# A change to a kernel

A Trainium2 kernel in Tile. Each change is traced through the code before it is run; then its result is given, and at the end why.

## The inputs

The reference program's inputs, by name, type and shape:

~~~text
L0_attn_x: float32 [8, 512, 512]
L0_attn_W_in: float32 [2048, 512]
L0_attn_conv_w: float32 [1024, 1, 4]
L0_attn_conv_b: float32 [1024]
L0_attn_W_x: float32 [33, 1024]
L0_attn_A_log: float32 [1024, 16]
L0_attn_dt_bias: float32 [1024]
L0_attn_out_W: float32 [512, 1024]
L0_attn_D: float32 [1024]
L0_ffn_ln1_w: float32 [512]
L0_ffn_ln2_w: float32 [512]
L0_ffn_Wq: float32 [512, 512]
L0_ffn_Wk: float32 [512, 512]
L0_ffn_Wv: float32 [512, 512]
L0_ffn_Wo: float32 [512, 512]
L0_ffn_A: float32 [512, 16]
L0_ffn_B: float32 [16, 2048]
L0_ffn_W_in_base: float32 [2048, 512]
L0_ffn_W_up_base: float32 [2048, 512]
L0_ffn_W_down: float32 [512, 2048]
~~~

## The kernel

This version passes the check below.

~~~python
import math
from contextlib import ExitStack
import concourse.bass as bass
import concourse.tile as tile
from concourse import mybir
from concourse._compat import with_exitstack
from concourse.bass import ts
from concourse.masks import make_identity
F32 = mybir.dt.float32
AF = mybir.ActivationFunctionType
ALU = mybir.AluOpType
AX = mybir.AxisListType
PSUM = bass.MemoryType.PSUM
DRAM = bass.MemoryType.DRAM
P = 128
NB = 8
S = 512
DM = 512
KT = DM // P
TT = S // P
DI = 1024
ND = DI // P
NS = 16
NH = 16
HD = DM // NH
HG = NH * HD // P
NF = 2048 // P
R = 16
LN_EPS = 1e-5
RMS_EPS = 1e-6
MOD_SCALE = 0.1
MASKED = -1e30
QD = 32
@with_exitstack
def mamba_gated_ffn_kernel(
    ctx: ExitStack,
    tc: tile.TileContext,
    x: bass.AP,
    w_in: bass.AP,
    conv_w: bass.AP,
    conv_b: bass.AP,
    w_x: bass.AP,
    a_log: bass.AP,
    dt_bias: bass.AP,
    out_w: bass.AP,
    d_skip: bass.AP,
    ln1_w: bass.AP,
    ln2_w: bass.AP,
    w_q: bass.AP,
    w_k: bass.AP,
    w_v: bass.AP,
    w_o: bass.AP,
    lora_a: bass.AP,
    lora_b: bass.AP,
    w_ffn: bass.AP,
    out: bass.AP,
):
    nc = tc.nc
    const = ctx.enter_context(tc.tile_pool(name="const", bufs=1))
    dram = ctx.enter_context(tc.tile_pool(name="scratch", bufs=1, space=DRAM))
    scr_x = [dram.tile([P, 2 * KT, S], F32, tag=f"scr_x{b}", name=f"scr_x{b}") for b in range(NB)]
    scr_m = [dram.tile([R, S], F32, tag=f"scr_m{b}", name=f"scr_m{b}") for b in range(NB)]
    scr_p = [dram.tile([2 * NS + 1, S], F32, tag=f"scr_p{b}", name=f"scr_p{b}") for b in range(NB)]
    scr_c = [dram.tile([DI, S], F32, tag=f"scr_c{b}", name=f"scr_c{b}") for b in range(NB)]
    scr_a = dram.tile([NS, DI], F32, tag="scr_a", name="scr_a")
    ident = const.tile([P, P], F32, tag="ident", name="ident")
    make_identity(nc, ident)
    stats = const.tile([P, NB, TT, 2], F32, tag="stats", name="stats")
    with ExitStack() as c1:
        wp = c1.enter_context(tc.tile_pool(name="a_w", bufs=1))
        row = c1.enter_context(tc.tile_pool(name="a_row", bufs=8))
        big = c1.enter_context(tc.tile_pool(name="a_big", bufs=2))
        sm = c1.enter_context(tc.tile_pool(name="a_small", bufs=4))
        pp = c1.enter_context(tc.tile_pool(name="a_p", bufs=8))
        ps_s = c1.enter_context(tc.tile_pool(name="a_ps_s", bufs=2, space=PSUM))
        ps_mm = c1.enter_context(tc.tile_pool(name="a_ps_mm", bufs=2, space=PSUM))
        ps_o = c1.enter_context(tc.tile_pool(name="a_ps_o", bufs=1, space=PSUM))
        xts = {}
        def load_x(b):
            xts[b] = []
            for tt in range(TT):
                xt = row.tile([P, DM], F32, tag="xt", name=f"xt_{b}_{tt}")
                nc.sync.dma_start(xt, x[b, ts(tt, P), :])
                xts[b].append(xt)
        load_x(0)
        ln1 = wp.tile([P, KT], F32, tag="ln1", name="ln1")
        nc.gpsimd.dma_start(ln1, ln1_w)
        ln2 = wp.tile([P, KT], F32, tag="ln2", name="ln2")
        nc.gpsimd.dma_start(ln2, ln2_w)
        a_sb = wp.tile([P, KT, R], F32, tag="a_sb", name="a_sb")
        nc.gpsimd.dma_start(a_sb, lora_a)
        wq = wp.tile([P, HG, KT, P], F32, tag="wq", name="wq")
        wk = wp.tile([P, HG, KT, P], F32, tag="wk", name="wk")
        wv = wp.tile([P, KT, DM], F32, tag="wv", name="wv")
        wo = wp.tile([P, KT, DM], F32, tag="wo", name="wo")
        nc.sync.dma_start(wv, w_v)
        nc.sync.dma_start(wq, w_q)
        nc.sync.dma_start(wk, w_k)
        nc.sync.dma_start(wo, w_o)
        eps_ln = wp.tile([P, 1], F32, tag="eps_ln", name="eps_ln")
        nc.vector.memset(eps_ln, LN_EPS)
        eps_rms = wp.tile([P, 1], F32, tag="eps_rms", name="eps_rms")
        nc.vector.memset(eps_rms, RMS_EPS)
        mask = wp.tile([P, P], F32, tag="mask", name="mask")
        nc.gpsimd.memset(mask, 0.0)
        nc.gpsimd.affine_select(
            out=mask, in_=mask, pattern=[[-1, P]], compare_op=ALU.is_ge,
            fill=MASKED, base=0, channel_multiplier=1,
        )
        woa = wp.tile([P, HG, R], F32, tag="woa", name="woa")
        for hg in range(HG):
            ps = ps_mm.tile([P, 512], F32, tag="mm", name=f"ps_woa_{hg}")
            for jt in range(KT):
                nc.tensor.matmul(
                    ps[:, :R], lhsT=wo[:, jt, ts(hg, P)], rhs=a_sb[:, jt, :],
                    start=(jt == 0), stop=(jt == KT - 1),
                )
            nc.vector.tensor_copy(woa[:, hg, :], ps[:, :R])
        scale = 1.0 / math.sqrt(HD)
        xhT, x1 = {}, {}
        norm, vals, qks, mods, outs = {}, {}, {}, {}, {}
        def normalise(b):
            xt = xts.pop(b)
            mv = sm.tile([P, TT, 2], F32, tag="mv", name=f"mv_{b}")
            for tt in range(TT):
                st = sm.tile([P, nc.vector.BN_STATS_DIM], F32, tag="bn", name=f"bn_{b}_{tt}")
                nc.vector.bn_stats(out=st, in_=xt[tt])
                nc.vector.bn_aggr(out=mv[:, tt, :], in_=st)
            sd = sm.tile([P, TT], F32, tag="sd", name=f"sd_{b}")
            nc.scalar.activation(sd, mv[:, :, 1], AF.Sqrt, bias=eps_ln)
            nc.vector.tensor_copy(stats[:, b, :, 0], mv[:, :, 0])
            nc.vector.reciprocal(stats[:, b, :, 1], sd)
            rstd = stats[:, b, :, 1]
            v2 = sm.tile([P, TT], F32, tag="v2", name=f"v2_{b}")
            nc.vector.tensor_tensor(v2, mv[:, :, 1], rstd, ALU.mult)
            nc.vector.tensor_tensor(v2, v2, rstd, ALU.mult)
            sd2 = sm.tile([P, TT], F32, tag="sd2", name=f"sd2_{b}")
            nc.scalar.activation(sd2, v2, AF.Sqrt, bias=eps_rms)
            rs2 = sm.tile([P, TT], F32, tag="rs2", name=f"rs2_{b}")
            nc.vector.reciprocal(rs2, sd2)
            norm[b] = []
            for tt in range(TT):
                n = row.tile([P, DM], F32, tag="xn", name=f"xn_{b}_{tt}", bufs=5)
                nc.vector.tensor_scalar(
                    n, xt[tt], stats[:, b, tt, 0:1], stats[:, b, tt, 1:2],
                    ALU.subtract, ALU.mult,
                )
                h = row.tile([P, DM], F32, tag="xh", name=f"xh_{b}_{tt}", bufs=5)
                nc.scalar.activation(h, n, AF.Copy, scale=rs2[:, tt : tt + 1])
                norm[b].append((n, h))
            xhT[b] = big.tile([P, 2 * KT, S], F32, tag="xnhT", name=f"xnhT_{b}")
            x1[b] = big.tile([P, KT, S], F32, tag="x1T", name=f"x1T_{b}")
            vals[b] = big.tile([P, TT, DM], F32, tag="v_sb", name=f"v_{b}")
        def turn(b, kt):
            ps = ps_mm.tile([P, 512], F32, tag="mm", name=f"ps_xn_{b}_{kt}")
            for tt in range(TT):
                nc.tensor.transpose(ps[:, ts(tt, P)], norm[b][tt][0][:, ts(kt, P)], ident)
            nc.vector.tensor_copy(xhT[b][:, kt, :], ps)
            ps = ps_mm.tile([P, 512], F32, tag="mm", name=f"ps_xh_{b}_{kt}")
            for tt in range(TT):
                nc.tensor.transpose(ps[:, ts(tt, P)], norm[b][tt][1][:, ts(kt, P)], ident)
            nc.scalar.activation(x1[b][:, kt, :], ps, AF.Copy, scale=ln1[:, kt : kt + 1])
            nc.vector.tensor_scalar(
                xhT[b][:, KT + kt, :], ps, ln2[:, kt : kt + 1], None, ALU.mult
            )
            if kt == KT - 1:
                nc.gpsimd.dma_start(scr_x[b], xhT[b])
        def values(b, tt):
            ps = ps_mm.tile([P, 512], F32, tag="mm", name=f"ps_v_{b}_{tt}")
            for kt in range(KT):
                nc.tensor.matmul(
                    ps, lhsT=x1[b][:, kt, ts(tt, P)], rhs=wv[:, kt, :],
                    start=(kt == 0), stop=(kt == KT - 1),
                )
            nc.scalar.copy(vals[b][:, tt, :], ps)
        def query_key(b, hg, w, nm):
            ps = ps_mm.tile([P, 512], F32, tag="mm", name=f"ps_{nm}_{b}_{hg}")
            for kt in range(KT):
                nc.tensor.matmul(
                    ps, lhsT=w[:, hg, kt, :], rhs=x1[b][:, kt, :],
                    start=(kt == 0), stop=(kt == KT - 1),
                )
            t = pp.tile([P, S], F32, tag=nm, name=f"{nm}_{b}_{hg}", bufs=2)
            if nm == "q":
                nc.scalar.copy(t, ps)
            else:
                nc.vector.tensor_copy(t, ps)
            qks[b, hg, nm] = t
        def probabilities(b, hg, qt, i):
            qT, kT = qks[b, hg, "q"], qks[b, hg, "k"]
            w = (qt + 1) * P
            at = f"{b}_{hg}_{qt}_{i}"
            sc = ps_s.tile([P, 2, 512], F32, tag="s", name=f"s_{at}")
            for n in range(2):
                h = 2 * i + n
                nc.tensor.matmul(
                    sc[:, n, :w], lhsT=qT[ts(h, HD), ts(qt, P)], rhs=kT[ts(h, HD), :w],
                    start=True, stop=True,
                )
            nc.vector.tensor_tensor(
                sc[:, :, qt * P : w], sc[:, :, qt * P : w],
                mask.unsqueeze(1).to_broadcast([P, 2, P]), ALU.add,
            )
            mx = sm.tile([P, 2], F32, tag="mx", name=f"mx_{at}")
            nc.vector.reduce_max(mx, sc[:, :, :w], axis=AX.X)
            nc.vector.tensor_scalar(mx, mx, -scale, None, ALU.mult)
            den = sm.tile([P, 2], F32, tag="den", name=f"den_{at}")
            pr = pp.tile([P, 2, S], F32, tag="p", name=f"p_{at}", bufs=4)
            for n in range(2):
                nc.scalar.activation(
                    pr[:, n, :w], sc[:, n, :w], AF.Exp, bias=mx[:, n : n + 1],
                    scale=scale, accum_out=den[:, n : n + 1],
                )
            nc.vector.reciprocal(den, den)
            for n in range(2):
                nc.vector.tensor_scalar(
                    pr[:, n, :w], pr[:, n, :w], den[:, n : n + 1], None, ALU.mult
                )
            return pr
        def attend(b, hg, qt, i, pr):
            w = (qt + 1) * P
            at = f"{b}_{hg}_{qt}_{i}"
            if (b, hg) not in outs:
                outs[b, hg] = ps_o.tile([P, S], F32, tag="o", name=f"o_ps_{b}_{hg}")
            o_ps = outs[b, hg]
            pts = []
            for n in range(2):
                ps = ps_mm.tile([P, 512], F32, tag="mm", name=f"ps_pt_{at}_{n}")
                for kt in range(qt + 1):
                    nc.tensor.transpose(ps[:, ts(kt, P)], pr[:, n, ts(kt, P)], ident)
                pt = pp.tile([P, S], F32, tag="pt", name=f"pt_{at}_{n}", bufs=6)
                if n == 0:
                    nc.scalar.copy(pt[:, :w], ps[:, :w])
                else:
                    nc.vector.tensor_copy(pt[:, :w], ps[:, :w])
                pts.append(pt)
            for kt in range(qt + 1):
                for n in range(2):
                    h = 2 * i + n
                    nc.tensor.matmul(
                        o_ps[ts(h, HD), ts(qt, P)],
                        lhsT=vals[b][:, kt, hg * P + h * HD : hg * P + (h + 1) * HD],
                        rhs=pts[n][:, ts(kt, P)],
                        start=(kt == 0), stop=(kt == qt),
                    )
            if (qt, i) != (TT - 1, 1):
                return
            if hg == 0:
                mods[b] = ps_o.tile([R, S], F32, tag="mod", name=f"mod_ps_{b}")
            o_sb = pp.tile([P, S], F32, tag="o_sb", name=f"o_{b}_{hg}", bufs=2)
            nc.scalar.copy(o_sb, o_ps)
            nc.tensor.matmul(
                mods[b], lhsT=woa[:, hg, :], rhs=o_sb, start=(hg == 0), stop=(hg == HG - 1)
            )
            if hg == HG - 1:
                modulation(b)
        def modulation(b):
            ha = ps_mm.tile([P, 512], F32, tag="mm", name=f"ps_ha_{b}")
            for kt in range(KT):
                nc.tensor.matmul(
                    ha[:R, :], lhsT=a_sb[:, kt, :], rhs=xhT[b][:, KT + kt, :],
                    start=(kt == 0), stop=(kt == KT - 1),
                )
            th = pp.tile([R, S], F32, tag="mod_t", name=f"mod_t_{b}", bufs=2)
            nc.scalar.activation(th, mods[b], AF.Tanh)
            nc.vector.scalar_tensor_tensor(th, th, MOD_SCALE, ha[:R, :], ALU.mult, ALU.mult)
            nc.gpsimd.dma_start(scr_m[b], th)
        def prepare(b):
            return (
                [lambda: normalise(b)]
                + [lambda kt=kt: turn(b, kt) for kt in range(KT)]
                + [lambda tt=tt: values(b, tt) for tt in range(TT)]
            )
        def project(b, hg):
            query_key(b, hg, wq, "q")
            query_key(b, hg, wk, "k")
        for part in prepare(0):
            part()
        project(0, 0)
        last = None
        for b in range(NB):
            if b + 1 < NB:
                load_x(b + 1)
                parts = prepare(b + 1)
            else:
                parts = []
            for hg in range(HG):
                for qt in range(TT):
                    for i in range(2):
                        pr = probabilities(b, hg, qt, i)
                        if last is not None:
                            attend(*last)
                        last = (b, hg, qt, i, pr)
                        if hg > 0 and parts:
                            parts.pop(0)()
                        if (qt, i) == (2, 0):
                            if hg + 1 < HG:
                                project(b, hg + 1)
                            elif b + 1 < NB:
                                project(b + 1, 0)
        attend(*last)
    wp = ctx.enter_context(tc.tile_pool(name="w", bufs=1))
    wst = ctx.enter_context(tc.tile_pool(name="wst", bufs=2))
    act = ctx.enter_context(tc.tile_pool(name="act", bufs=2))
    xcp = ctx.enter_context(tc.tile_pool(name="xcp", bufs=2 * ND))
    mp = ctx.enter_context(tc.tile_pool(name="mp", bufs=NF))
    scan = ctx.enter_context(tc.tile_pool(name="scan", bufs=9))
    tmp = ctx.enter_context(tc.tile_pool(name="tmp", bufs=2))
    ps_mm = ctx.enter_context(tc.tile_pool(name="ps_mm", bufs=4, space=PSUM))
    ps_y = ctx.enter_context(tc.tile_pool(name="ps_y", bufs=1, space=PSUM))
    ps_a = ctx.enter_context(tc.tile_pool(name="ps_a", bufs=1, space=PSUM))
    def const_tile(shape, name, src):
        t = wp.tile(shape, F32, tag=name, name=name)
        nc.sync.dma_start(t, src)
        return t
    xnt, ht = {}, {}
    def load_xn(b):
        xnt[b] = act.tile([P, KT, S], F32, tag="xnt", name=f"xnt_{b}")
        nc.sync.dma_start(xnt[b], scr_x[b][:, :KT, :])
    def load_h(b):
        ht[b] = act.tile([P, KT, S], F32, tag="ht", name=f"ht_{b}", bufs=1)
        nc.sync.dma_start(ht[b], scr_x[b][:, KT:, :])
        modh[b] = act.tile([2 * QD, S], F32, tag="modh", name=f"modh_{b}", bufs=1)
        for i in range(2):
            nc.sync.dma_start(modh[b][i * QD : i * QD + R, :], scr_m[b])
    xc, gates, mlp, modh, spread, ys = {}, {}, {}, {}, {}, {}
    load_xn(0)
    cw = const_tile([P, ND, 4], "cw", conv_w)
    cb = const_tile([P, ND], "cb", conv_b)
    dsk = const_tile([P, ND], "dsk", d_skip)
    al = scan.tile([P, ND, NS], F32, tag="x", name="al")
    nc.sync.dma_start(al, a_log)
    alt = scan.tile([NS, ND, P], F32, tag="x", name="alt")
    for h in range(2):
        ps = ps_mm.tile([P, 512], F32, tag="mm", name=f"ps_al_{h}")
        for d in range(4):
            nc.tensor.transpose(ps[:NS, ts(d, P)], al[:, 4 * h + d, :], ident)
        nc.vector.tensor_copy(
            alt[:, 4 * h : 4 * h + 4, :], ps[:NS, :].rearrange("n (d p) -> n d p", d=4)
        )
    nc.sync.dma_start(scr_a, alt.rearrange("n d p -> n (d p)"))
    an = wp.tile([P, ND * 4, 4], F32, tag="an", name="an")
    for n in range(NS):
        nc.sync.dma_start(
            an[n * 8 : n * 8 + 8], scr_a[n].rearrange("(g c i) -> c g i", c=8, i=4)
        )
    dtb = const_tile([P, ND], "dtb", dt_bias)
    wx = const_tile([P, ND, 2 * NS + 1], "wx", w_x)
    lob = wp.tile([2 * QD, NF // 2, P], F32, tag="lob", name="lob")
    for i in range(2):
        nc.sync.dma_start(
            lob[i * QD : i * QD + R], lora_b.rearrange("r (f i c) -> i r f c", i=2, c=P)[i]
        )
    nc.vector.tensor_scalar(cw, cw, 0.5, None, ALU.mult)
    nc.vector.tensor_scalar(cb, cb, 0.5, None, ALU.mult)
    nc.scalar.activation(an, an, AF.Exp)
    nc.vector.tensor_scalar(an, an, -1.0, None, ALU.mult)
    ones = wp.tile([P, P], F32, tag="ones", name="ones")
    nc.vector.memset(ones, 1.0)
    dts = wp.tile([P, 1], F32, tag="dts", name="dts")
    nc.vector.reduce_sum(dts, dtb, axis=AX.X)
    ps = ps_mm.tile([P, 512], F32, tag="mm", name="ps_dtb")
    nc.tensor.matmul(ps[:, 0:1], lhsT=ones, rhs=dts, start=True, stop=True)
    mb = wp.tile([P, 1], F32, tag="mb", name="mb")
    nc.vector.tensor_scalar(mb, ps[:, 0:1], 1.0 / DI, None, ALU.mult)
    sel = wp.tile([P, 4, QD], F32, tag="sel", name="sel")
    for i in range(4):
        w = scan.tile([P, NS, QD], F32, tag="x", name=f"sel_{i}")
        nc.gpsimd.memset(w, 0.0)
        nc.gpsimd.affine_select(
            out=w, in_=w, pattern=[[-QD, NS], [-1, QD]], compare_op=ALU.not_equal,
            fill=1.0, base=i, channel_multiplier=4,
        )
        nc.vector.reduce_sum(sel[:, i, :], w.rearrange("p n m -> p m n"), axis=AX.X)
    decay = ps_a.tile([P, 2, S], F32, tag="decay", name="decay")
    nc.vector.memset(decay[:, :, 0:1], 0.0)
    dtb_ps = ps_a.tile([P, S], F32, tag="dtb_ps", name="dtb_ps")
    def in_proj(b, c):
        w = loaded.pop(("win", b, c))
        ps = ps_mm.tile([P, 512], F32, tag="mm", name=f"ps_in_{b}_{c}")
        for kt in range(KT):
            nc.tensor.matmul(
                ps, lhsT=w[:, kt, :], rhs=xnt[b][:, kt, :], start=(kt == 0), stop=(kt == KT - 1)
            )
        return ps
    loaded = {}
    def load_win(b, c):
        w = wst.tile([P, KT, P], F32, tag="win", name=f"win_{b}_{c}", bufs=3)
        nc.sync.dma_start(w, w_in[c])
        loaded["win", b, c] = w
    def load_gu(b, f):
        w = wst.tile([P, 2, KT, P], F32, tag="wgu", name=f"wgu_{b}_{f}", bufs=3)
        nc.sync.dma_start(w, w_ffn[f][:, :2])
        loaded["wgu", b, f] = w
    def load_down(b, m, q):
        w = wst.tile([P, NF // 4, P], F32, tag="wd", name=f"wd_{b}_{m}_{q}", bufs=5)
        nc.sync.dma_start(w, w_ffn[ts(q, NF // 4), :, 2, m, :].rearrange("f p c -> p f c"))
        loaded["wd", b, m, q] = w
    def load_out(b, m):
        w = wst.tile([P, ND, P], F32, tag="wout", name=f"wout_{b}_{m}", bufs=2)
        nc.sync.dma_start(w, out_w[:, :, ts(m, P)])
        loaded["wout", b, m] = w
    def conv_in(b, d):
        st = {}
        def taps():
            ps = st["ps"]
            acc = st["acc"]
            for k in (2, 1, 0):
                sh = 3 - k
                nc.vector.scalar_tensor_tensor(
                    acc[:, sh:], ps[:, : S - sh], cw[:, d, k : k + 1], acc[:, sh:],
                    ALU.mult, ALU.add,
                )
            nc.scalar.activation(ps, acc, AF.Tanh)
        def silu():
            t = xcp.tile([P, S], F32, tag="xc", name=f"xc_{b}_{d}")
            nc.vector.scalar_tensor_tensor(t, st["ps"], 1.0, st["acc"], ALU.add, ALU.mult)
            xc[b, d] = t
        def store():
            nc.sync.dma_start(scr_c[b][ts(d, P), :], xc[b, d])
        def run():
            ps = in_proj(b, d)
            acc = tmp.tile([P, S], F32, tag="conv", name=f"conv_{b}_{d}")
            nc.scalar.activation(acc, ps, AF.Identity, bias=cb[:, d : d + 1], scale=cw[:, d, 3:4])
            st.update(ps=ps, acc=acc)
            return [(1, taps), (2, silu), (4, store)]
        return [(4, [("win", lambda: load_win(b, d))], run)]
    def z_gate(b, d):
        st = {}
        def gate():
            t = tmp.tile([P, S], F32, tag="z", name=f"z_{b}_{d}")
            nc.vector.scalar_tensor_tensor(t, st["th"], 1.0, st["ps"], ALU.add, ALU.mult)
            gates[b, d] = t
        def run():
            ps = in_proj(b, ND + d)
            th = tmp.tile([P, S], F32, tag="th", name=f"zth_{b}_{d}", bufs=3)
            nc.scalar.activation(th, ps, AF.Tanh, scale=0.5)
            st.update(ps=ps, th=th)
            return [(1, gate)]
        return [(4, [("win", lambda: load_win(b, ND + d))], run)]
    def gate_up(b, fp):
        st = {}
        def product(i, which):
            w = loaded["wgu", b, 2 * fp + i]
            ps = ps_mm.tile([P, 512], F32, tag="mm", name=f"ps_gu_{b}_{fp}_{i}_{which}")
            for kt in range(KT):
                nc.tensor.matmul(
                    ps, lhsT=w[:, which, kt, :], rhs=ht[b][:, kt, :],
                    start=(kt == 0), stop=(which == 1 and kt == KT - 1),
                )
            st[i, which] = ps
            return []
        def modulated():
            for i in range(2):
                nc.tensor.matmul(
                    st[i, 0], lhsT=lob[i * QD : i * QD + R, fp, :],
                    rhs=modh[b][i * QD : i * QD + R, :], start=False, stop=True,
                )
            for i in range(2):
                th = tmp.tile([P, S], F32, tag="th", name=f"gth_{b}_{fp}_{i}", bufs=3)
                nc.scalar.activation(th, st[i, 0], AF.Tanh, scale=0.5)
                st["th", i] = th
            return [(1, lambda: gate(0)), (1, lambda: gate(1))]
        def gate(i):
            m = mp.tile([P, S], F32, tag="m", name=f"m_{b}_{2 * fp + i}")
            nc.vector.scalar_tensor_tensor(m, st["th", i], 1.0, st[i, 0], ALU.add, ALU.mult)
            mlp[b, 2 * fp + i] = m
        def up(i):
            m = mlp[b, 2 * fp + i]
            nc.vector.scalar_tensor_tensor(m, m, 0.5, st[i, 1], ALU.mult, ALU.mult)
        def second(i):
            product(i, 1)
            loaded.pop(("wgu", b, 2 * fp + i))
            return [(2, lambda: up(i))]
        return [
            (4, [("wgu", lambda: load_gu(b, 2 * fp))], lambda: product(0, 0)),
            (4, [("wgu", lambda: load_gu(b, 2 * fp + 1))], lambda: product(1, 0)),
            (1, [], modulated),
            (4, [], lambda: second(0)),
            (4, [], lambda: second(1)),
        ]
    def finish(b, m):
        st = {}
        def down(q):
            if q == 0:
                st["acc"] = ps_mm.tile([P, 512], F32, tag="mm", name=f"ps_acc_{b}_{m}")
            w = loaded.pop(("wd", b, m, q))
            for j in range(NF // 4):
                f = q * (NF // 4) + j
                nc.tensor.matmul(
                    st["acc"], lhsT=w[:, j, :], rhs=mlp[b, f], start=(f == 0), stop=(f == NF - 1)
                )
            return [(1, residual)] if q == 3 else []
        def residual():
            f = tmp.tile([P, S], F32, tag="f", name=f"f_{b}_{m}")
            nc.vector.tensor_tensor(f, st["acc"], xnt[b][:, m, :], ALU.add)
            nc.scalar.activation(st["acc"], f, AF.Tanh, scale=0.5)
            st["f"] = f
        def out_proj(q):
            if q == 0:
                st["ps"] = ps_mm.tile([P, 512], F32, tag="mm", name=f"ps_out_{b}_{m}")
            w = loaded["wout", b, m]
            for d in range(4 * q, 4 * q + 4):
                nc.tensor.matmul(
                    st["ps"], lhsT=w[:, d, :], rhs=xc[b, d], start=(d == 0), stop=(d == ND - 1)
                )
            if q == 1:
                loaded.pop(("wout", b, m))
                return [(1, product), (3, turn), (5, add), (7, store)]
            return []
        def product():
            f = st["f"]
            nc.vector.scalar_tensor_tensor(f, st["acc"], 1.0, f, ALU.add, ALU.mult)
            nc.vector.scalar_tensor_tensor(f, f, 0.5, st["ps"], ALU.mult, ALU.mult)
            xt = tmp.tile([P, TT, P], F32, tag="xt", name=f"fx_{b}_{m}")
            nc.sync.dma_start(xt, x[b, :, ts(m, P)].rearrange("(t p) c -> p t c", p=P))
            st["xt"] = xt
        def turn():
            ps = ps_mm.tile([P, 512], F32, tag="mm", name=f"ps_turn_{b}_{m}")
            for tt in range(TT):
                nc.tensor.transpose(ps[:, ts(tt, P)], st["f"][:, ts(tt, P)], ident)
            st["pt"] = ps
        def add():
            xt = st["xt"]
            nc.vector.tensor_tensor(
                xt, st["pt"].rearrange("p (t c) -> p t c", t=TT), xt, ALU.add
            )
        def store():
            nc.sync.dma_start(out[b, :, ts(m, P)].rearrange("(t p) c -> p t c", p=P), st["xt"])
        return [
            (4, [("wd", lambda q=q: load_down(b, m, q))], lambda q=q: down(q)) for q in range(4)
        ] + [
            (4, [("wout", lambda: load_out(b, m))], lambda: out_proj(0)),
            (5, [], lambda: out_proj(1)),
        ]
    def step_size(b):
        st = {}
        W = 2 * NS + 1
        def project(tt):
            if tt == 0:
                st["ps"] = ps_mm.tile([P, 512], F32, tag="mm", name=f"ps_p_{b}")
            for d in range(ND):
                nc.tensor.matmul(
                    st["ps"][:, tt * W : (tt + 1) * W], lhsT=xc[b, d][:, ts(tt, P)],
                    rhs=wx[:, d, :], start=(d == 0), stop=(d == ND - 1),
                )
            return [(1, softplus)] if tt == TT - 1 else []
        def softplus():
            ps = st["ps"][:, : TT * W].rearrange("p (t w) -> p t w", t=TT)
            s = tmp.tile([P, 5, TT], F32, tag="sp", name=f"sp_{b}")
            v, ee, ww, ln, dd = (s[:, i, :] for i in range(5))
            p = tmp.tile([P, TT, W], F32, tag="p", name=f"p_{b}")
            nc.vector.tensor_scalar(v, ps[:, :, W - 1], mb, None, ALU.add)
            nc.scalar.activation(ww, v, AF.Abs)
            nc.scalar.activation(ee, ww, AF.Exp, scale=-1.0)
            nc.vector.tensor_scalar(ww, ee, 1.0, None, ALU.add)
            nc.scalar.activation(ln, ww, AF.Ln)
            nc.vector.tensor_scalar(dd, ww, 1.0, None, ALU.subtract)
            nc.vector.tensor_scalar(ww, dd, 0.0, None, ALU.is_equal)
            nc.vector.tensor_tensor(ln, ln, ww, ALU.add)
            nc.vector.tensor_tensor(dd, dd, ww, ALU.add)
            nc.vector.reciprocal(dd, dd)
            nc.vector.tensor_tensor(ln, ln, dd, ALU.mult)
            nc.vector.tensor_tensor(ln, ln, ee, ALU.mult)
            nc.vector.scalar_tensor_tensor(p[:, :, W - 1], v, 0.0, ln, ALU.max, ALU.add)
            nc.vector.tensor_tensor(
                p[:, :, :NS], ps[:, :, :NS],
                p[:, :, W - 1 : W].to_broadcast([P, TT, NS]), ALU.mult,
            )
            nc.vector.tensor_copy(p[:, :, NS : 2 * NS], ps[:, :, NS : 2 * NS])
            st["p"] = p
        def turn():
            ps = ps_mm.tile([P, 512], F32, tag="mm", name=f"ps_pt_{b}")
            for tt in range(TT):
                nc.tensor.transpose(ps[:W, ts(tt, P)], st["p"][:, tt, :], ident)
            pt = tmp.tile([W, S], F32, tag="pt", name=f"pt_{b}", bufs=1)
            nc.scalar.copy(pt, ps[:W, :])
            nc.sync.dma_start(scr_p[b], pt)
            sb = act.tile([P, S], F32, tag="bb", name=f"bb_{b}")
            nc.sync.dma_start(sb, rows(b, 0))
            sc = act.tile([P, S], F32, tag="cc", name=f"cc_{b}")
            nc.sync.dma_start(sc, rows(b, NS))
            sd = act.tile([P, S], F32, tag="dt", name=f"dt_{b}")
            nc.sync.dma_start(sd, scr_p[b][2 * NS, :].partition_broadcast(P))
            spread[b] = (sb, sc, sd)
            return []
        parts = [(2, [], lambda tt=tt: project(tt)) for tt in range(TT)]
        return parts, [(1, [], turn)]
    def rows(b, at):
        r = scr_p[b][at : at + NS, :]
        return r.unsqueeze(1).to_broadcast([NS, P // NS, S])
    STEPS = ND * 8
    TOTAL = NB * STEPS
    xs = {}
    def place(k):
        b, r = divmod(k, STEPS)
        cbk, r = divmod(r, 8)
        ip, j = divmod(r, 4)
        return b, cbk, j, 2 * ip
    def load_scan(k):
        if k >= TOTAL:
            return
        b, cbk, j, i0 = place(k)
        t = scan.tile([P, 2, S], F32, tag="x", name=f"x_{k}")
        r = scr_c[b][cbk * P + j * QD : cbk * P + (j + 1) * QD, :]
        r = r.rearrange("(c i) t -> c (i t)", i=4)[:, i0 * S : (i0 + 2) * S]
        nc.sync.dma_start(t, r.partition_broadcast(NS))
        xs[k] = t
    def decays(k):
        if k >= TOTAL:
            return
        b, cbk, j, i0 = place(k)
        for n in range(2):
            g = cbk * NS + j * 4 + i0 + n
            nc.scalar.activation(
                decay[:, n, 1:], spread[b][2][:, 1:], AF.Exp, scale=an[:, g // 4, g % 4 : g % 4 + 1]
            )
    def inputs(k):
        if k >= TOTAL:
            return
        b = place(k)[0]
        t = xs[k]
        if k % 2 == 0:
            if k % STEPS == 0:
                nc.scalar.copy(dtb_ps, spread[b][0])
            nc.vector.tensor_tensor(t, t, dtb_ps.unsqueeze(1).to_broadcast([P, 2, S]), ALU.mult)
        else:
            nc.gpsimd.tensor_tensor(
                t, t, spread[b][0].unsqueeze(1).to_broadcast([P, 2, S]), ALU.mult
            )
    def scan_step(k):
        t = xs[k].rearrange("p i t -> p (i t)")
        nc.vector.tensor_tensor_scan(
            t, decay.rearrange("p i t -> p (i t)"), t, 0.0, ALU.mult, ALU.add
        )
    def outputs(k):
        b = place(k)[0]
        t = xs[k]
        nc.gpsimd.tensor_tensor(
            t, t, spread[b][1].unsqueeze(1).to_broadcast([P, 2, S]), ALU.mult
        )
    def sum_states(k):
        b, cbk, _, i0 = place(k)
        if i0 == 0:
            ys[b, cbk] = ps_y.tile([P, S], F32, tag="y", name=f"y_{b}_{cbk}")
        y = ys[b, cbk]
        for n in range(2):
            for j in range(4):
                nc.tensor.matmul(
                    y[ts(j, QD), :], lhsT=sel[:, i0 + n, :], rhs=xs[k - 3 + j][:, n, :],
                    start=(i0 + n == 0), stop=(i0 + n == 3),
                )
        for j in range(4):
            xs.pop(k - 3 + j)
        return [(1, lambda: finish_y(b, cbk))] if i0 == 2 else []
    def finish_y(b, d):
        t, y = xc[b, d], ys.pop((b, d))
        nc.vector.scalar_tensor_tensor(y, t, dsk[:, d : d + 1], y, ALU.mult, ALU.add)
        nc.vector.scalar_tensor_tensor(t, y, 0.5, gates.pop((b, d)), ALU.mult, ALU.mult)
    def batch_parts(b):
        first = []
        if b > 0:
            for m in range(KT):
                first += finish(b - 1, m)
        pairs = [gate_up(b, fp) for fp in range(NF // 2)]
        convs, sizes = [], ([], [])
        if b + 1 < NB:
            convs = [conv_in(b + 1, d) for d in range(ND)]
            sizes = step_size(b + 1)
        rest = list(pairs[0])
        if b + 1 < NB:
            rest.insert(0, (0, [("xn", lambda: load_xn(b + 1))], lambda: []))
        for i in range(1, NF // 2):
            for _ in range(2 if i in (2, 4, 5) else 1):
                if convs:
                    rest += convs.pop(0)
            rest += pairs[i]
            if b + 1 < NB and i == NF // 2 - 3:
                rest += sizes[0]
            if b + 1 < NB and i == NF // 2 - 2:
                rest += sizes[1]
        if b + 1 < NB:
            rest.append((0, [("h", lambda: load_h(b + 1))], lambda: []))
        parts = first + rest
        total = sum(p[0] for p in parts) + 4 * ND
        done, out_, z = 0, [], 0
        for p in parts:
            while z < ND and done >= total * (8 * z) / STEPS:
                out_ += z_gate(b, z)
                done += 4
                z += 1
            out_.append(p)
            done += p[0]
        while z < ND:
            out_ += z_gate(b, z)
            z += 1
        return out_
    queue = []
    limits = {"win": 3, "wgu": 3, "wd": 5, "wout": 2, "xn": 1, "h": 1}
    held = {}
    state = {"load": 0, "run": 0, "chunk": 0}
    later = {}
    def prefetch():
        while state["load"] < min(len(queue), state["run"] + 8):
            for kind, fn in queue[state["load"]][1]:
                if kind == "xn" or kind == "h":
                    if state["load"] > state["run"]:
                        return
                elif sum(held.values()) >= 0 and held.get(kind, 0) >= limits[kind] - 1:
                    return
                held[kind] = held.get(kind, 0) + 1
                fn()
            state["load"] += 1
    def run_part():
        prefetch()
        units, loads, fn = queue[state["run"]]
        state["run"] += 1
        for kind, _ in loads:
            held[kind] -= 1
        for delay, f in fn() or []:
            later.setdefault(state["chunk"] + delay, []).append(f)
        prefetch()
        return units
    def next_chunk():
        state["chunk"] += 1
        for f in later.pop(state["chunk"], []):
            f()
    def flush():
        while later:
            next_chunk()
    for d in range(ND):
        queue.extend(conv_in(0, d))
    sizes = step_size(0)
    while state["run"] < len(queue):
        run_part()
        next_chunk()
    load_h(0)
    flush()
    queue.extend(sizes[0])
    while state["run"] < len(queue):
        run_part()
    flush()
    queue.extend(sizes[1])
    run_part()
    for k in range(6):
        load_scan(k)
    inputs(0)
    inputs(1)
    decays(0)
    bursts = {}
    for b in range(NB):
        n0 = len(queue)
        queue.extend(batch_parts(b))
        total = sum(p[0] for p in queue[n0:])
        done = 0
        for s in range(STEPS):
            k = b * STEPS + s
            for c in range(2):
                next_chunk()
                if c == 0 and k in bursts:
                    for delay, f in sum_states(bursts.pop(k)):
                        later.setdefault(state["chunk"] + delay, []).append(f)
                while state["run"] < len(queue) and done < total * (2 * s + c + 1) / (2 * STEPS):
                    done += run_part()
                if c == 0:
                    load_scan(k + 6)
                    scan_step(k)
                    decays(k + 1)
                    outputs(k)
                    if k % 4 == 3:
                        bursts[k + 2] = k
            inputs(k + 2)
    while bursts:
        k = min(bursts)
        next_chunk()
        for delay, f in sum_states(bursts.pop(k)):
            later.setdefault(state["chunk"] + delay, []).append(f)
        next_chunk()
    flush()
    for m in range(KT):
        queue.extend(finish(NB - 1, m))
    while state["run"] < len(queue):
        run_part()
        next_chunk()
    flush()
def _laid_out(inputs):
    import numpy as np
    a = {k: np.asarray(v) for k, v in inputs.items()}
    def chunks(w):
        return w.reshape(-1, P, w.shape[1] // P, P).transpose(0, 3, 2, 1)
    def inner(w):
        w = w.reshape(w.shape[0] // P, P, *w.shape[1:])
        return w.transpose(1, 0, *range(2, w.ndim))
    down = a["L0_ffn_W_down"].T.reshape(NF, P, 1, KT, P)
    gate = chunks(a["L0_ffn_W_in_base"])[:, :, None]
    up = chunks(a["L0_ffn_W_up_base"])[:, :, None]
    laid = {
        "x": a["L0_attn_x"],
        "w_in": chunks(a["L0_attn_W_in"]),
        "conv_w": inner(a["L0_attn_conv_w"][:, 0, :]),
        "conv_b": inner(a["L0_attn_conv_b"]),
        "w_x": inner(a["L0_attn_W_x"].T),
        "a_log": inner(a["L0_attn_A_log"]),
        "dt_bias": inner(a["L0_attn_dt_bias"]),
        "out_w": inner(a["L0_attn_out_W"].T),
        "d_skip": inner(a["L0_attn_D"]),
        "ln1_w": inner(a["L0_ffn_ln1_w"]),
        "ln2_w": inner(a["L0_ffn_ln2_w"]),
        "w_q": chunks(a["L0_ffn_Wq"]).transpose(1, 0, 2, 3),
        "w_k": chunks(a["L0_ffn_Wk"]).transpose(1, 0, 2, 3),
        "w_v": inner(a["L0_ffn_Wv"].T),
        "w_o": inner(a["L0_ffn_Wo"]),
        "lora_a": inner(a["L0_ffn_A"]),
        "lora_b": a["L0_ffn_B"],
        "w_ffn": np.concatenate([gate, up, down], axis=2),
    }
    return {k: np.ascontiguousarray(v) for k, v in laid.items()}
def kernel(**inputs):
    import concourse.bacc as bacc
    from concourse.bass_utils import run_bass_kernel_spmd
    nc = bacc.Bacc("TRN2", target_bir_lowering=False, num_devices=1)
    arrays, args = {}, []
    for name, a in _laid_out(inputs).items():
        arrays[f"in_{name}"] = a
        args.append(
            nc.dram_tensor(f"in_{name}", a.shape, mybir.dt.from_np(a.dtype), kind="ExternalInput").ap()
        )
    out = nc.dram_tensor("out_0", (NB, S, DM), F32, kind="ExternalOutput").ap()
    with tile.TileContext(nc) as tc:
        mamba_gated_ffn_kernel(tc, *args, out)
    r = run_bass_kernel_spmd(nc, [arrays], core_ids=[0])
    return r.results[0]["out_0"]
~~~

## The check

Each version is built for the chip and then run in the instruction-level simulator with its race detector on. The run must end, and the outputs must be finite and agree with the reference within bounds. A version can fail by a data race, a semaphore race, a deadlock, NaN or inf, wrong values, a read of memory that it has not written, or a refusal by the build. The simulator fills memory that was never written with NaN and refuses most reads of bytes that still belong to an earlier tile. Tile gives a tile its slot at its first write; tiles of one tag take their slots in the order in which the code first writes them, while other ready work may be reordered; a deadlock over slots is found when the kernel is built.

## Change 1, to the kernel above

~~~diff
--- before.py
+++ after.py
@@ -309,6 +309,7 @@
     ps_mm = ctx.enter_context(tc.tile_pool(name="ps_mm", bufs=4, space=PSUM))
     ps_y = ctx.enter_context(tc.tile_pool(name="ps_y", bufs=1, space=PSUM))
     ps_a = ctx.enter_context(tc.tile_pool(name="ps_a", bufs=1, space=PSUM))
+    ctx.enter_context(tc.manual_schedule())
     def const_tile(shape, name, src):
         t = wp.tile(shape, F32, tag=name, name=name)
         nc.sync.dma_start(t, src)
@@ -742,7 +743,7 @@
     flush()
     queue.extend(sizes[1])
     run_part()
-    for k in range(6):
+    for k in range(4):
         load_scan(k)
     inputs(0)
     inputs(1)
@@ -757,18 +758,18 @@
             k = b * STEPS + s
             for c in range(2):
                 next_chunk()
-                if c == 0 and k in bursts:
+                if c == 1 and k in bursts:
                     for delay, f in sum_states(bursts.pop(k)):
                         later.setdefault(state["chunk"] + delay, []).append(f)
                 while state["run"] < len(queue) and done < total * (2 * s + c + 1) / (2 * STEPS):
                     done += run_part()
                 if c == 0:
-                    load_scan(k + 6)
+                    load_scan(k + 4)
                     scan_step(k)
                     decays(k + 1)
                     outputs(k)
                     if k % 4 == 3:
-                        bursts[k + 2] = k
+                        bursts[k + 1] = k
             inputs(k + 2)
     while bursts:
         k = min(bursts)
~~~

### Trace

1. Hunks in order.
 a. `ctx.enter_context(tc.manual_schedule())` is entered after the second-half pools. It covers every second-half instruction and tag.
 b. The prologue loads 4 scan tiles instead of 6 (tag "x", pool `scan`, bufs=9).
 c. `sum_states` moves from c == 0 to c == 1.
 d. `load_scan(k + 6)` becomes `load_scan(k + 4)`.
 e. The burst key moves from k+2 to k+1.

2. Hunk a. The body of `manual_schedule` is not printed. The name implies that the written order replaces the scheduler's reordering. The question is therefore whether every slot request comes, in code order, after the release it needs.

3. Tag "x". Take k=3: tiles 0..3 are summed at step 4, c=1. `load_scan` has by then reached 8 (step 4, c=0), so tiles 0..8 are live, exactly 9. Step 5 requests tile 9, after tile 0's last reader. Middle trip k=35: the burst is at step 36, tiles 32..40 are live, and step 37 asks for 41. The last burst has k=511 and key 512; `while bursts` pops it. The count fits in code order. The old distances held tiles 0..10 and relied on delayed loads.

4. Are tiles present when read? The prologue loads 0..3, and `inputs(0)` and `inputs(1)` read 0 and 1. Step k calls `inputs(k + 2)`, and tile k+2 was requested at step k-2. At step 60 `load_scan(64)` reads `scr_c[1]`; its stores follow convs that all precede pair 5, near step 50. That closes.

5. Key timing. `bursts[k + 1] = k` is written in c=0 of step k and tested in c=1 of step k+1, so no key is missed. `finish_y` falls at c=0 of the step after, half a step earlier than before. Gate d is produced around steps 8d to 8d+2 and popped at 8d+9. `y` (bufs=1) is next requested at step 8d+12. `out_proj(1)` of the first `finish` starts near s=4, after `finish_y` at s=2.

6. Other tags in code order. `xn` and `h` load only when `state["load"]` equals `state["run"]`, so older readers are already written. `mp` (16) and `xcp` (16) refill after the previous batch's `finish` parts. Tag "mm" (4): a pair writes two tiles freed one chunk after `modulated`, then two freed two chunks later; a 4-unit part spans about 1.7 chunks (total 309 over 128), so no more than four are live. `wd` (5) allows 4 held plus one in use. `wout` (2) allows one held plus one in use.

7. Tag "wgu", bufs=3. The guard is `held.get(kind, 0) >= limits[kind] - 1`, so two may be held. `run_part` does `held[kind] -= 1` when `product(0, 0)` runs, but that weight is read again by `product(i, 1)` in `second(i)`.
 By hand, with pair 0 at r0:
 - w0 and w1 loaded, held 2.
 - Part r0 runs: held 1, prefetch loads w2, held 2. Live: w0, w1, w2.
 - Part r0+1 runs: held 1. The window reaches below r0+10. The next `product(1, 0)` sits at about r0+7 with one conv between, and `win` is under its limit, so prefetch calls `load_gu` for w3.
 Live: four tiles over three slots. w0's last reader, `second(0)` at r0+3, has not been written yet.

8. Does some line close this? `loaded.pop(("wgu", ...))` only drops a Python name, after the second product. Nothing in the guard counts tiles between their two products. With reordering allowed, the DMA of w3 could be placed after `second(0)`. In the fixed written order w3's first write asks for a slot whose release follows it, so placement cannot proceed. The diff reworks tag "x" for this condition but leaves "wgu" alone.

9. A qualification. If only each engine's order were fixed, the sync queue could stall at w3 while TensorE went on to `second(0)`, whose operands were requested earlier; then no cycle would follow. The printed lines do not settle which holds.

10. Weighing. The scan changes hold together: no unwritten read, stale key or changed value appears. The weak place is the fourth "wgu" tile, met in the first batch, under a fixed order. The forecast is a slot deadlock found at build, with real doubt from step 9.

Verdict before the run: it deadlocks (chance of passing: 36 in 100).

### Result

The version passed the check. It also gave the right result on a Trainium2 chip.

## Why change 1 passed

A near version deadlocked:

~~~text
DeadlockException: Deadlock detected!
Tile x_69_11031 (needed by I-11032, InstDMACopy from kernel.py::608) is waiting for a slot of tag 'x' of pool 'scan' (bufs=9); all of that tag's slots are held by x_60_10867, x_61_10889, x_62_10904, x_63_10926, x_64_10950, x_65_10962, x_66_10974, x_67_10996, x_68_11012.
If the tiles on a line above must be live at the same time, raise bufs= for their tag or give some of them another tag.
  line 830, in kernel: with tile.TileContext(nc) as tc:
~~~

From that version to this one:

~~~diff
--- before.py
+++ after.py
@@ -744,5 +744,5 @@
     queue.extend(sizes[1])
     run_part()
-    for k in range(6):
+    for k in range(4):
         load_scan(k)
     inputs(0)
@@ -759,5 +759,5 @@
             for c in range(2):
                 next_chunk()
-                if c == 0 and k in bursts:
+                if c == 1 and k in bursts:
                     for delay, f in sum_states(bursts.pop(k)):
                         later.setdefault(state["chunk"] + delay, []).append(f)
@@ -765,10 +765,10 @@
                     done += run_part()
                 if c == 0:
-                    load_scan(k + 6)
+                    load_scan(k + 4)
                     scan_step(k)
                     decays(k + 1)
                     outputs(k)
                     if k % 4 == 3:
-                        bursts[k + 2] = k
+                        bursts[k + 1] = k
             inputs(k + 2)
     while bursts:
~~~

The risk is tag "x" of pool `scan`, `bufs=9`. Each `load_scan` tile is held until `sum_states` sums its group of four.

The near version wrote `load_scan(k + 6)` with `bursts[k + 2] = k`, tested at `c == 0`. At step 63 it asked for x_69 while 60 to 68 were live. The release of 60 to 63 was written at step 65, and the message lists exactly those nine holders.

Its batch edge likely closed the cycle; the message does not name the pair. `prefetch` stops at `len(queue)`, so batch 1's first `win` and `wd` loads are written at step 64, behind x_69 on the sync queue. TensorE needs them for parts written before the sum at step 65. Requests such as x_9 at step 3 also outran their release and built, because weights for the parts in between were already requested.

Now step 63 asks for x_67, the eighth live tile, and step 64 for x_68, the ninth. The sum under `c == 1` at step 64 is written before step 65 asks for x_69. `bursts[k + 1] = k` and `load_scan(k + 4)` thus put every release before its request. This rule comes from code and message. The original kernel had the longer distances without `manual_schedule` and passed, likely protected by reordering.

The trace in hindsight. Step 8 went wrong: "a slot whose release follows it, so placement cannot proceed" assumed one total order over all engines. Step 7's count of four "wgu" tiles stands, and this passing version has that overrun, as the near version did, which got past it to x_69. It is a stall rather than a cycle. `prefetch` loads in queue order, so every part up to `second(0)` has its weights requested before w3, and TensorE can release w0 while sync waits. Step 9 held this answer but step 10 gave it too little weight; following which later sync DMA `second(0)` needs would have shown none.

Step 3 counted tag "x" correctly, though "relied on delayed loads" left out the batch edge where waiting becomes a cycle. Step 5 puts `finish_y` of the old batch's last block "at s=2"; its own 8d+9 with d = 7 gives step 65, s=1. The conclusion there still holds. Step 4's "near step 50" fits the later batches, with a total of 309; in batch 0 the total is 209 and the last store to `scr_c[1]` is written near step 43, still before step 60.

To carry over. When a written order replaces reordering, a slot request ahead of its release is fatal only if the releasing work is itself queued behind that request, or needs that request or something queued behind it. Follow that chain, above all where a prefetch window ends at a batch edge.
